# A change to a kernel

A Trainium2 kernel in raw Bass. Each change is traced through the code before it is run; then its result is given, and at the end why.

## The inputs

From the reference program:

~~~python
kernel_name = 'mk_metaformer_d1_conv_nchw512_r4_11ce72'
~~~

The reference program's inputs, by name, type and shape:

~~~text
x: float32 [4, 128, 16, 16]
L0_conv_gamma: float32 [128]
L0_conv_beta: float32 [128]
L0_conv_Wqkv: float32 [384, 128]
L0_conv_bqkv: float32 [384]
L0_conv_Wproj: float32 [128, 128]
L0_conv_bproj: float32 [128]
L0_ffn_qidx: int32 [128, 128]
L0_ffn_scales: float32 [1024]
L0_ffn_W: float32 [128, 128]
~~~

## The kernel

This version passes the check below. Lines that stand in the diff are not repeated here, as marked.

~~~python
from contextlib import ExitStack
import concourse.bass as bass
from concourse import mybir
ALU = mybir.AluOpType
ACT = mybir.ActivationFunctionType
AX_X = mybir.AxisListType.X
F32 = mybir.dt.float32
F32R = mybir.dt.float32r
I32 = mybir.dt.int32
NF4 = [-1.0, -0.6961928009986877, -0.5250730514526367, -0.39491748809814453, -0.28444138169288635,
       -0.18477343022823334, -0.09105003625154495, 0.0, 0.07958029955625534, 0.16093020141124725,
       0.24611230194568634, 0.33791524171829224, 0.44070982933044434, 0.5626170039176941,
       0.7229568362236023, 1.0]
NF4_BLOCK = 16
EPS_CHANNEL = 1e-6
EPS_ATTN = 1e-5
EPS_FFN = 1e-5
def metaformer_kernel(nc, x, gamma, beta, wqkv, bqkv, wproj, bproj, qidx, scales, wffn, out):
    B, C, HH, WW = x.shape
    T = HH * WW
    NH = 8
    D = C // NH
    P = 128
    NT = T // P
    TERMS = 4
    SROWS = TERMS * D
    MROWS = 2
# ... lines 28 to 39 stand in the diff
    col = lambda v: v.rearrange("(c a) -> c a", a=1)
    with ExitStack() as ctx:
        def sb(name, shape, dt=F32):
            return ctx.enter_context(nc.sbuf_tensor(name, shape, dt))
        def pb(name, shape):
            return ctx.enter_context(nc.psum_tensor(name, shape, F32))
        def sem(name):
            return ctx.enter_context(nc.semaphore(name))
        xs = sb("xs", [P, B, T])
# ... lines 49 to 65 stand in the diff
        st6 = sb("st6", [P, 2, B, NT, 6])
# ... lines 67 to 83 stand in the diff
        ot = sb("ot", [P, 2, T])
# ... lines 85 to 108 stand in the diff
        pe_s, ex_ok, pe_av, os_ok = sem("pe_s"), sem("ex_ok"), sem("pe_av"), sem("os_ok")
        pe_on, rden_ok, on_ok, pe_ot, ot_ok = (sem(n) for n in ("pe_on", "rden_ok", "on_ok", "pe_ot", "ot_ok"))
# ... lines 111 to 130 stand in the diff
                sp.wait_ge(res_ok, b + 1)
# ... lines 132 to 144 stand in the diff
                sp.dma_start(stk[SROWS:SROWS + MROWS, b, h0:h0 + GH, Q, :].bitcast(F32), mt[:, g % 2, :].bitcast(F32)).then_inc(m_in[g % 2], 16)
                if g == NGRP - 2:
                    store(0)
            for b in range(1, B):
                store(b)
# ... lines 150 to 208 stand in the diff
                act.activation(lnv[:, 0, b, :], mv[:, 0, b, :, 1], ACT.Ln, bias=eps1[:, 0:1], scale=1.0 + EPS_ATTN).then_inc(ln1, 1)
                act.wait_ge(ln1, b + 1)
                act.activation(rstd[:, 0, b, :], lnv[:, 0, b, :], ACT.Exp, scale=-0.5).then_inc(r1, 1)
            def affine(b):
# ... lines 213 to 279 stand in the diff
                for t in range(NT):
                    dve.wait_ge(bn, NT * b + t + 1)
                    dve.bn_aggr(mv[:, which, b, t, :], st6[:, which, b, t, :]).then_inc(mvs, 1)
# ... lines 283 to 390 stand in the diff
                pe.wait_ge(x_in[b], 16)
                for t in range(NT):
                    last = turn(front(b)[:, t * C:(t + 1) * C], xs[:, b, t * P:(t + 1) * P])
                last.then_inc(pe_xt, 1)
# ... lines 395 to 544 stand in the diff
_INS = ['x', 'L0_conv_gamma', 'L0_conv_beta', 'L0_conv_Wqkv', 'L0_conv_bqkv', 'L0_conv_Wproj', 'L0_conv_bproj',
        'L0_ffn_qidx', 'L0_ffn_scales', 'L0_ffn_W']
def kernel(**inputs):
    import numpy as _np
    import concourse.bacc as _bacc
    from concourse import mybir as _mybir
    from concourse.bass_utils import run_bass_kernel_spmd as _run
    nc = _bacc.Bacc("TRN2", target_bir_lowering=False, num_devices=1)
    arrays, args = {}, []
    for name in _INS:
        a = _np.ascontiguousarray(inputs[name])
        arrays[f"in_{name}_dram"] = a
        args.append(nc.dram_tensor(f"in_{name}_dram", a.shape, _mybir.dt.from_np(a.dtype), kind="ExternalInput").ap())
    shape = inputs['x'].shape
    out = nc.dram_tensor("out_0_dram", shape, _mybir.dt.float32, kind="ExternalOutput").ap()
    metaformer_kernel(nc, *args, out)
    r = _run(nc, [arrays], core_ids=[0])
    return r.results[0]["out_0_dram"]
~~~

## The check

Each version is built for the chip and then run in the instruction-level simulator with its race detector on. The run must end, and the outputs must be finite and agree with the reference within bounds. A version can fail by a data race, a semaphore race, a deadlock, NaN or inf, wrong values, a read of memory that it has not written, or a refusal by the build. The simulator fills memory that was never written with NaN and refuses most reads of bytes that still belong to an earlier tile.

## Change 1, to the kernel above

~~~diff
--- before.py
+++ after.py
@@ -28,12 +28,14 @@
     GH = 4
     NG = NH // GH
     NGRP = B * NG
-    UH = 2
-    NU = B * NH // UH
     NB = B * NH
-    LAG = 4
-    NE = 4
-    EW = UH * NT * T
+    NM, NX = 3, 2
+    EARLY = 2
+    LAG = 12
+    DVE_FROM = 2
+    MT_AT = 8
+    NM_STEP = 1
+    NE = 8
     assert C == P and NT == 2 and D == 16 and T == 256
     x_v = x.rearrange("b c h w -> b c (h w)")
     out_v = out.rearrange("b c h w -> b c (h w)")
@@ -49,17 +51,18 @@
         xb = sb("xb", [P, B, T])
         ident = sb("ident", [P, P])
         gcol, bcol, bpcol = sb("gcol", [P, 1]), sb("bcol", [P, 1]), sb("bpcol", [P, 1])
+        bvcol = sb("bvcol", [P, 1])
+        bpv = sb("bpv", [P, 1])
         bqk = sb("bqk", [P, 2])
-        bv = sb("bv", [P, NH, D])
         wqkv_n = sb("wqkv_n", [P, 3, C])
         wproj_n, wffn_n = sb("wproj_n", [P, C]), sb("wffn_n", [P, C])
         wqk_t = sb("wqk_t", [P, 2, D, NH])
         wv_t = sb("wv_t", [P, NH, D])
-        wproj_t, wffn_t = sb("wproj_t", [P, C]), sb("wffn_t", [P, C])
+        wx_t = sb("wx_t", [P, 2, C])
+        wproj_t, wffn_t = wx_t[:, 0, :], wx_t[:, 1, :]
         qidx_i, qidx_f = sb("qidx_i", [P, C], I32), sb("qidx_f", [P, C])
         scale_s = sb("scale_s", [P, C // NF4_BLOCK])
-        pick = sb("pick", [P, 2, C])
-        lora = sb("lora", [P, 2, C])
+        pick = sb("pick", [P, len(NF4), C])
         lora_s = sb("lora_s", [P, C // NF4_BLOCK, NF4_BLOCK])
         w2_t = sb("w2_t", [P, C])
         eps1, eps2 = sb("eps1", [P, 1]), sb("eps2", [P, 1])
@@ -67,17 +70,17 @@
         mv = sb("mv", [P, 2, B, NT, 2])
         lnv = sb("lnv", [P, 2, B, NT])
         rstd = sb("rstd", [P, 2, B, NT])
-        tn = sb("tn", [P, 2, NT, C])
-        tc = sb("tc", [P, 2, T])
+        tn = sb("tn", [P, B, NT, C])
+        tc = sb("tc", [P, B, T])
         KHI, KLO, QHI, QLO = range(4)
         hl = sb("hl", [P, B, 4, T], F32R)
         K, Q = 0, 1
-        stk = sb("stk", [SROWS + MROWS, B, NH, 2, T], F32R)
+        stk = sb("stk", [P, B, NH, 2, T], F32R)
         vp = sb("vp", [P, B, NT, NH, 32])
         mx = sb("mx", [P, 2, NT, GH])
         nm = sb("nm", [P, 2, NT, MROWS, GH], F32R)
         mt = sb("mt", [MROWS * GH, 2, T], F32R)
-        ex = sb("ex", [P, NE, UH, NT, T])
+        ex = sb("ex", [P, NE, NT, T])
         os_ = sb("os_", [P, 2, NG, T])
         rden = sb("rden", [P, 2, NT, NH])
         on = sb("on", [P, 2, NT, NH, D])
@@ -85,24 +88,27 @@
         t2n = sb("t2n", [P, 2, NT, C])
         t2c = sb("t2c", [P, 2, T])
         res = sb("res", [P, B, T])
-        SE = pb("SE", [P, 2, 2 * 512])
-        SM = pb("SM", [P, 2, 512])
+        SE = pb("SE", [P, NX, NT * T])
+        SM = pb("SM", [P, NM, NT * T])
         OB = pb("OB", [P, NG, T])
+        TA = pb("TA", [P, 512])
         TB = pb("TB", [P, 512])
         def front(b):
-            return SE[:, b // 2, (b % 2) * 512:(b % 2 + 1) * 512]
+            return (SE[:, 0, :], SE[:, 1, :], OB[:, :, :].rearrange("p g q -> p (g q)"), TA[:, :])[b]
+        def qk_bank(b):
+            return SM[:, b, :] if b < NM else TB[:, :]
         x_in = [sem(f"x_in{b}") for b in range(B)]
         wqkv_in, affine_in, bqk_in, bv_in = sem("wqkv_in"), sem("affine_in"), sem("bqk_in"), sem("bv_in")
         wproj_in, wffn_in, nf4_in, bproj_in = sem("wproj_in"), sem("wffn_in"), sem("nf4_in"), sem("bproj_in")
         ident_zero, ident_ok, eps_ok = sem("ident_zero"), sem("ident_ok"), sem("eps_ok")
-        ones_ok, vones_ok, xb_ok = sem("ones_ok"), sem("vones_ok"), sem("xb_ok")
+        fill_dve, fill_pool, pe_bpv, bpv_ok = sem("fill_dve"), sem("fill_pool"), sem("pe_bpv"), sem("bpv_ok")
+        vones_ok, xb_ok = sem("vones_ok"), sem("xb_ok")
         nf4_step, lora_ok = sem("nf4_step"), sem("lora_ok")
         pe_w, w_ok, pe_w2, w2_ok, pe_wx, wx_ok = (sem(n) for n in ("pe_w", "w_ok", "pe_w2", "w2_ok", "pe_wx", "wx_ok"))
         pe_xt, bn1, mv1, ln1, r1, tn_ok = (sem(n) for n in ("pe_xt", "bn1", "mv1", "ln1", "r1", "tn_ok"))
         pe_tc, tc_ok, pe_qk, hi_ok, lo_ok = (sem(n) for n in ("pe_tc", "tc_ok", "pe_qk", "hi_ok", "lo_ok"))
         pe_v, v_ok = sem("pe_v"), sem("v_ok")
-        stk_sp = [sem(f"stk_sp{b}") for b in range(B)]
-        stk_pool = [sem(f"stk_pool{b}") for b in range(B)]
+        stk_in = [sem(f"stk_in{b}") for b in range(B)]
         pe_max, max_ok, nmh_ok, nml_ok = sem("pe_max"), sem("max_ok"), sem("nmh_ok"), sem("nml_ok")
         pe_mt, mt_ok = sem("pe_mt"), sem("mt_ok")
         m_in = [sem("m_in0"), sem("m_in1")]
@@ -111,20 +117,48 @@
         pe_x1, bn2, mv2, ln2, r2, t2n_ok = (sem(n) for n in ("pe_x1", "bn2", "mv2", "ln2", "r2", "t2n_ok"))
         pe_t2, t2c_ok, pe_f, res_ok = (sem(n) for n in ("pe_t2", "t2c_ok", "pe_f", "res_ok"))
         stored = sem("stored")
-        def exp_unit(s):
-            return s - LAG if 0 <= s - LAG < NU else None
+        def max_head(s):
+            return s if s < NB else None
+        def exp_head(s):
+            return s - LAG if 0 <= s - LAG < NB else None
+        def group(s, first):
+            g, r = divmod(s - first, GH)
+            return g if r == 0 and 0 <= g < NGRP else None
+        def mt_group(s):
+            return group(s, MT_AT)
+        def nm_group(v, step):
+            return group(v, GH + NM_STEP * step)
         def av_group(s):
-            g, odd = divmod(s - LAG - 2, 2)
-            return g if not odd and 0 <= g < NGRP else None
-        def mt_group(s):
-            g, odd = divmod(s - 2, 2)
-            return g if not odd and 0 <= g < NGRP else None
-        def tail(s, k):
-            b, r = divmod(s - k - (LAG + 4), 2 * NG)
+            return group(s, LAG + GH + 1)
+        ON, OT, X1, LN2, T2, FFN = 1, 3, 5, 6, 8, 10
+        def tail(s, at):
+            b, r = divmod(s - at - (LAG + NH + 1), NH)
             return b if r == 0 and 0 <= b < B else None
-        STEPS = NU + LAG + 8
-        W2_STEP = LAG + 3
+        STEPS = NB + LAG + 1 + FFN + 1
+        W2_STEP = LAG + NH
         block = ctx.enter_context(nc.Block())
+        def keep_output(eng, copy, s):
+            g = av_group(s)
+            if g is not None and (g // NG >= DVE_FROM) == (eng is nc.vector):
+                b, gi = divmod(g, NG)
+                eng.wait_ge(pe_av, g + 1)
+                if b >= 2 and gi == 0:
+                    eng.wait_ge(pe_on, b - 1)
+                copy(os_[:, b % 2, gi, :], OB[:, gi, :]).then_inc(os_ok, 1)
+        def keep_ot(eng, copy, s):
+            b = tail(s, OT)
+            if b is not None and (b >= DVE_FROM) == (eng is nc.vector):
+                eng.wait_ge(pe_ot, b + 1)
+                if b >= 2:
+                    eng.wait_ge(pe_f, b - 1)
+                copy(ot[:, b % 2, :], TA[:, 0:T]).then_inc(ot_ok, 1)
+        def keep_t2(eng, copy, s):
+            b = tail(s, T2)
+            if b is not None and (b >= DVE_FROM) == (eng is nc.vector):
+                eng.wait_ge(pe_t2, b + 1)
+                if b >= 2:
+                    eng.wait_ge(pe_f, b - 1)
+                copy(t2c[:, b % 2, :], TB[:, 0:T]).then_inc(t2c_ok, 1)
         @block.sync
         def _(sp):
             def store(b):
@@ -132,13 +166,24 @@
                 sp.dma_start(out_v[b], res[:, b, :]).then_inc(stored, 16)
             sp.dma_start(xs[:, 0, :], x_v[0]).then_inc(x_in[0], 16)
             sp.dma_start(wqkv_n[:, :, :], wqkv.rearrange("(a p) c -> p a c", p=P)).then_inc(wqkv_in, 16)
-            for b in range(1, B):
-                sp.dma_start(xs[:, b, :], x_v[b]).then_inc(x_in[b], 16)
+            sp.dma_start(xs[:, 1, :], x_v[1]).then_inc(x_in[1], 16)
+            sp.dma_start(xs[:, 2, :], x_v[2]).then_inc(x_in[2], 16)
+            sp.dma_start(xs[:, 3, :], x_v[3]).then_inc(x_in[3], 16)
+            with nc.allow_non_contiguous_dma(reason="small vectors, one element per partition"):
+                for part in (1, 0):
+                    sp.dma_start(bqk[:, part:part + 1], bqkv.rearrange("(h p d a) -> p d h a", h=NH, p=3, a=1)[part]).then_inc(bqk_in, 16)
+            sp.dma_start(wproj_n[:, :], wproj).then_inc(wproj_in, 16)
+            sp.dma_start(wffn_n[:, :], wffn).then_inc(wffn_in, 16)
+            sp.dma_start(qidx_i[:, :], qidx).then_inc(nf4_in, 16)
+            sp.dma_start(scale_s[:, :], scales.rearrange("(o j) -> o j", o=P)).then_inc(nf4_in, 16)
             for b in range(B):
                 sp.wait_ge(hi_ok, 2 * b + 2)
-                sp.dma_start(stk[0:D, b, :, :, :].bitcast(F32), hl[:, b, KHI:QHI + 1:2, :].bitcast(F32)).then_inc(stk_sp[b], 16)
+                sp.dma_start(stk[0:D, b, :, :, :].bitcast(F32), hl[:, b, KHI:QHI + 1:2, :].bitcast(F32)).then_inc(stk_in[b], 16)
+                sp.wait_ge(lo_ok, 2 * b + 1)
+                sp.dma_start(stk[D:2 * D, b, :, :, :].bitcast(F32), hl[:, b, KLO:QHI + 1, :].bitcast(F32)).then_inc(stk_in[b], 16)
                 sp.wait_ge(lo_ok, 2 * b + 2)
-                sp.dma_start(stk[D:2 * D, b, :, :, :].bitcast(F32), hl[:, b, KLO:QHI + 1, :].bitcast(F32)).then_inc(stk_sp[b], 16)
+                sp.dma_start(stk[2 * D:3 * D, b, :, :, :].bitcast(F32), hl[:, b, KHI:QLO + 1:3, :].bitcast(F32)).then_inc(stk_in[b], 16)
+                sp.dma_start(stk[3 * D:4 * D, b, :, :, :].bitcast(F32), hl[:, b, KLO:QLO + 1:2, :].bitcast(F32)).then_inc(stk_in[b], 16)
             for g in range(NGRP):
                 b, h0 = g // NG, GH * (g % NG)
                 sp.wait_ge(mt_ok, g + 1)
@@ -150,59 +195,49 @@
             sp.wait_ge(stored, 16 * B)
         @block.gpsimd
         def _(pool):
-            with nc.allow_non_contiguous_dma(reason="small vector, one element per partition"):
-                for part in (0, 1):
-                    pool.dma_start(bqk[:, part:part + 1], bqkv.rearrange("(h p d a) -> p d h a", h=NH, p=3, a=1)[part]).then_inc(bqk_in, 16)
-                pool.dma_start(bpcol[:, :], col(bproj)).then_inc(bproj_in, 16)
             pool.memset(ident[:, :], 0.0).then_inc(ident_zero, 1)
             pool.wait_ge(ident_zero, 1)
             pool.affine_select(out=ident[:, :], in_=ident[:, :], compare_op=ALU.not_equal, fill=1.0, base=0,
                                pattern=[[-1, P]], channel_multiplier=1).then_inc(ident_ok, 1)
-            pool.dma_start(qidx_i[:, :], qidx).then_inc(nf4_in, 16)
-            pool.dma_start(scale_s[:, :], scales.rearrange("(o j) -> o j", o=P)).then_inc(nf4_in, 16)
+            def fill(b, part, value, n):
+                if n:
+                    pool.wait_ge(fill_pool, n)
+                pool.memset(stk[SROWS:P, b, :, part, :].bitcast(F32), value).then_inc(fill_pool, 1)
+            pool.wait_ge(ident_ok, 1)
+            fill(0, Q, 0.0, 0)
+            pool.wait_ge(fill_pool, 1)
             pool.memset(vp[:, :, :, :, D:32].rearrange("p b t h d -> p (b t h) d"), 1.0).then_inc(vones_ok, 1)
-            for b in range(B):
-                pool.wait_ge(hi_ok, 2 * b + 2)
-                pool.wait_ge(lo_ok, 2 * b + 2)
-                pool.dma_start(stk[2 * D:3 * D, b, :, :, :].bitcast(F32), hl[:, b, KHI:QLO + 1:3, :].bitcast(F32)).then_inc(stk_pool[b], 16)
-                pool.dma_start(stk[3 * D:4 * D, b, :, :, :].bitcast(F32), hl[:, b, KLO:QLO + 1:2, :].bitcast(F32)).then_inc(stk_pool[b], 16)
-                if b == 0:
-                    pool.wait_ge(vones_ok, 1)
-                    for c in range(B):
-                        if c:
-                            pool.wait_ge(ones_ok, c)
-                        pool.memset(stk[SROWS:SROWS + MROWS, c, :, K, :].bitcast(F32), 1.0).then_inc(ones_ok, 1)
-            pool.wait_ge(ones_ok, B)
+            with nc.allow_non_contiguous_dma(reason="small vectors, one element per partition"):
+                pool.dma_start(bvcol[:, :], bqkv.rearrange("(h p d a) -> p h d a", h=NH, p=3, a=1)[2]).then_inc(bv_in, 16)
+                pool.dma_start(bpcol[:, :], col(bproj)).then_inc(bproj_in, 16)
+            pool.wait_ge(vones_ok, 1)
+            for b in (1, 2):
+                fill(b, K, 1.0, 2 * b - 1)
+                fill(b, Q, 0.0, 2 * b)
+            pool.wait_ge(fill_pool, 5)
             pool.wait_ge(nf4_in, 32)
             pool.tensor_copy(qidx_f[:, :], qidx_i[:, :]).then_inc(nf4_step, 1)
             pool.wait_ge(nf4_step, 1)
-            n = 1
             for k, value in enumerate(NF4):
-                dst = lora[:, 0, :] if k == 0 else pick[:, k % 2, :]
-                pool.tensor_scalar(dst, qidx_f[:, :], float(k), value, ALU.is_equal, ALU.mult).then_inc(nf4_step, 1)
-                n += 1
+                pool.tensor_scalar(pick[:, k, :], qidx_f[:, :], float(k), value, ALU.is_equal, ALU.mult).then_inc(nf4_step, 1)
+            n, half = 1 + len(NF4), len(NF4) // 2
+            while half:
                 pool.wait_ge(nf4_step, n)
-                if k:
-                    pool.tensor_tensor(lora[:, k % 2, :], lora[:, (k - 1) % 2, :], dst, ALU.add).then_inc(nf4_step, 1)
-                    n += 1
-                    pool.wait_ge(nf4_step, n)
-            last = lora[:, (len(NF4) - 1) % 2, :].rearrange("o (j k) -> o j k", k=NF4_BLOCK)
-            pool.tensor_tensor(lora_s[:, :, :], last,
+                pool.tensor_tensor(pick[:, 0:half, :], pick[:, 0:half, :], pick[:, half:2 * half, :], ALU.add).then_inc(nf4_step, 1)
+                n, half = n + 1, half // 2
+            pool.wait_ge(nf4_step, n)
+            pool.tensor_tensor(lora_s[:, :, :], pick[:, 0, :].rearrange("o (j k) -> o j k", k=NF4_BLOCK),
                                scale_s[:, :].unsqueeze(2).to_broadcast([P, C // NF4_BLOCK, NF4_BLOCK]),
                                ALU.mult).then_inc(lora_ok, 1)
-            pool.wait_ge(bproj_in, 16)
-            for b in range(B):
-                pool.wait_ge(x_in[b], 16)
-                pool.tensor_scalar(xb[:, b, :], xs[:, b, :], bpcol[:, 0:1], None, ALU.add).then_inc(xb_ok, 1)
+            pool.wait_ge(lora_ok, 1)
+            fill(3, K, 1.0, 5)
+            fill(3, Q, 0.0, 6)
         @block.scalar
         def _(act):
+            act.preload_act_table_set("natural_log_exp_and_others")
             with nc.allow_non_contiguous_dma(reason="small vectors, one element per partition"):
                 act.dma_start(gcol[:, :], col(gamma)).then_inc(affine_in, 16)
                 act.dma_start(bcol[:, :], col(beta)).then_inc(affine_in, 16)
-            act.preload_act_table_set("natural_log_exp_and_others")
-            act.dma_start(bv[:, :, :], bqkv.rearrange("(h p d) -> p h d", h=NH, p=3)[2].partition_broadcast(P)).then_inc(bv_in, 16)
-            act.dma_start(wproj_n[:, :], wproj).then_inc(wproj_in, 16)
-            act.dma_start(wffn_n[:, :], wffn).then_inc(wffn_in, 16)
             act.wait_ge(eps_ok, 2)
             def norm1_rstd(b):
                 act.wait_ge(mv1, NT * (b + 1))
@@ -213,67 +248,74 @@
                 act.wait_ge(pe_tc, b + 1)
                 if b == 0:
                     act.wait_ge(affine_in, 32)
-                if b >= 2:
-                    act.wait_ge(pe_v, b - 1)
-                act.activation(tc[:, b % 2, :], front(b)[:, T:2 * T], ACT.Identity, bias=bcol[:, 0:1],
+                act.activation(tc[:, b, :], front(b)[:, T:2 * T], ACT.Identity, bias=bcol[:, 0:1],
                                scale=gcol[:, 0:1]).then_inc(tc_ok, 1)
             def split_hi(b):
                 act.wait_ge(pe_qk, b + 1)
                 if b == 0:
                     act.wait_ge(bqk_in, 32)
-                act.activation(hl[:, b, KHI, :], SM[:, b % 2, 0:T], ACT.Identity, bias=bqk[:, 1:2]).then_inc(hi_ok, 1)
-                act.activation(hl[:, b, QHI, :], SM[:, b % 2, T:2 * T], ACT.Identity, bias=bqk[:, 0:1]).then_inc(hi_ok, 1)
+                act.activation(hl[:, b, KHI, :], qk_bank(b)[:, 0:T], ACT.Identity, bias=bqk[:, 1:2]).then_inc(hi_ok, 1)
+                act.activation(hl[:, b, QHI, :], qk_bank(b)[:, T:2 * T], ACT.Identity, bias=bqk[:, 0:1]).then_inc(hi_ok, 1)
+            def keep_v(b):
+                act.wait_ge(pe_v, b + 1)
+                if b == 0:
+                    act.wait_ge(vones_ok, 1)
+                act.activation(vp[:, b, :, :, 0:D].rearrange("p t h d -> p (t h) d"),
+                               front(b)[:, 0:NT * C].rearrange("p (x d) -> p x d", d=D), ACT.Copy).then_inc(v_ok, 1)
             norm1_rstd(0)
             norm1_rstd(1)
             affine(0)
-            split_hi(0)
             norm1_rstd(2)
             affine(1)
-            split_hi(1)
+            split_hi(0)
             norm1_rstd(3)
             affine(2)
+            split_hi(1)
+            act.wait_ge(pe_wx, 1)
+            act.activation(wx_t[:, :, :].rearrange("c a o -> c (a o)"), TB[:, 0:2 * C], ACT.Copy).then_inc(wx_ok, 1)
+            affine(3)
+            keep_v(0)
             split_hi(2)
-            affine(3)
+            act.wait_ge(pe_bpv, 1)
+            act.wait_ge(bproj_in, 16)
+            act.activation(bpv[:, :], TB[:, 0:1], ACT.Identity, bias=bpcol[:, 0:1]).then_inc(bpv_ok, 1)
+            keep_v(1)
             split_hi(3)
-            act.wait_ge(pe_wx, 1)
-            act.activation(wproj_t[:, :], OB[:, 0, 0:C], ACT.Copy).then_inc(wx_ok, 1)
-            act.activation(wffn_t[:, :], OB[:, 0, C:2 * C], ACT.Copy).then_inc(wx_ok, 1)
+            keep_v(2)
+            keep_v(3)
+            act.wait_ge(bpv_ok, 1)
+            for b in range(B):
+                act.wait_ge(x_in[b], 16)
+                act.activation(xb[:, b, :], xs[:, b, :], ACT.Identity, bias=bpv[:, 0:1]).then_inc(xb_ok, 1)
+            copy = lambda dst, src: act.activation(dst, src, ACT.Copy)
             for s in range(STEPS):
-                u = exp_unit(s)
-                if u is not None:
-                    act.wait_ge(pe_s, u + 1)
-                    if u >= NE:
-                        act.wait_ge(pe_av, (u - NE) // 2 + 1)
-                    act.activation(ex[:, u % NE, :, :, :].rearrange("p h t q -> p (h t q)"), SE[:, u % 2, :], ACT.Exp,
-                                   scale=float(D) ** -0.5).then_inc(ex_ok, 1)
-                b = tail(s, 0)
-                if b is not None:
-                    act.wait_ge(pe_av, NG * (b + 1))
-                    if b >= 2:
-                        act.wait_ge(pe_on, b - 1)
-                    act.activation(os_[:, b % 2, :, :], OB[:, :, :], ACT.Copy).then_inc(os_ok, 1)
-                b = tail(s, 2)
-                if b is not None:
-                    act.wait_ge(pe_ot, b + 1)
-                    if b >= 2:
-                        act.wait_ge(pe_f, b - 1)
-                    act.activation(ot[:, b % 2, :], TB[:, 0:T], ACT.Copy).then_inc(ot_ok, 1)
-                b = tail(s, 3)
+                g = mt_group(s)
+                if g is not None:
+                    act.wait_ge(pe_mt, g + 1)
+                    if g >= 2:
+                        act.wait_ge(m_in[g % 2], 16 * (g // 2))
+                    act.activation(mt[:, g % 2, :], TA[0:MROWS * GH, 0:T], ACT.Copy).then_inc(mt_ok, 1)
+                b = tail(s, LN2)
                 if b is not None:
                     act.wait_ge(mv2, NT * (b + 1))
                     act.activation(lnv[:, 1, b, :], mv[:, 1, b, :, 1], ACT.Ln, bias=eps2[:, 0:1]).then_inc(ln2, 1)
                     act.wait_ge(ln2, b + 1)
                     act.activation(rstd[:, 1, b, :], lnv[:, 1, b, :], ACT.Exp, scale=-0.5).then_inc(r2, 1)
-                b = tail(s, 4)
-                if b is not None:
-                    act.wait_ge(pe_t2, b + 1)
-                    if b >= 2:
-                        act.wait_ge(pe_f, b - 1)
-                    act.activation(t2c[:, b % 2, :], TB[:, 0:T], ACT.Copy).then_inc(t2c_ok, 1)
+                v = exp_head(s)
+                if v is not None:
+                    act.wait_ge(pe_s, v + 1)
+                    if v >= NE:
+                        act.wait_ge(pe_av, (v - NE) // GH + 1)
+                    act.activation(ex[:, v % NE, :, :].rearrange("p t q -> p (t q)"), SE[:, v % NX, :], ACT.Exp,
+                                   scale=float(D) ** -0.5).then_inc(ex_ok, 1)
+                keep_output(act, copy, s)
+                keep_ot(act, copy, s)
+                keep_t2(act, copy, s)
         @block.vector
         def _(dve):
             dve.memset(eps1[:, :], EPS_ATTN * EPS_CHANNEL).then_inc(eps_ok, 1)
             dve.memset(eps2[:, :], EPS_FFN).then_inc(eps_ok, 1)
+            dve.memset(stk[SROWS:P, 0, :, K, :].bitcast(F32), 1.0).then_inc(fill_dve, 1)
             def stats(which, b, src, bn, mvs):
                 for t in range(NT):
                     dve.bn_stats(st6[:, which, b, t, :], src[:, t * C:(t + 1) * C]).then_inc(bn, 1)
@@ -283,108 +325,95 @@
             def normalize(which, b, dst, src, r, done):
                 dve.wait_ge(r, b + 1)
                 for t in range(NT):
-                    dve.tensor_scalar(dst[:, b % 2, t, :], src[:, t * C:(t + 1) * C], mv[:, which, b, t, 0:1],
+                    dve.tensor_scalar(dst[:, t, :], src[:, t * C:(t + 1) * C], mv[:, which, b, t, 0:1],
                                       rstd[:, which, b, t:t + 1], ALU.subtract, ALU.mult).then_inc(done, 1)
             def norm1_stats(b):
                 dve.wait_ge(pe_xt, b + 1)
                 stats(0, b, front(b), bn1, mv1)
             def norm1_apply(b):
-                if b >= 2:
-                    dve.wait_ge(pe_tc, b - 1)
-                normalize(0, b, tn, front(b), r1, tn_ok)
+                normalize(0, b, tn[:, b, :, :], front(b), r1, tn_ok)
             def split_lo(b):
                 dve.wait_ge(hi_ok, 2 * b + 2)
                 for i, (hi, lo) in enumerate(((KHI, KLO), (QHI, QLO))):
-                    dve.scalar_tensor_tensor(out=hl[:, b, lo, :], in0=SM[:, b % 2, i * T:(i + 1) * T],
+                    dve.scalar_tensor_tensor(out=hl[:, b, lo, :], in0=qk_bank(b)[:, i * T:(i + 1) * T],
                                              scalar=bqk[:, 1 - i:2 - i], in1=hl[:, b, hi, :].bitcast(F32),
                                              op0=ALU.add, op1=ALU.subtract).then_inc(lo_ok, 1)
-            def v_bias(b):
-                dve.wait_ge(pe_v, b + 1)
-                if b == 0:
-                    dve.wait_ge(bv_in, 16)
-                for t in range(NT):
-                    dve.tensor_tensor(vp[:, b, t, :, 0:D],
-                                      front(b)[:, t * C:(t + 1) * C].rearrange("p (h d) -> p h d", h=NH),
-                                      bv[:, :, :], ALU.add).then_inc(v_ok, 1)
-            def evac_mt(g):
-                dve.wait_ge(pe_mt, g + 1)
-                if g >= 2:
-                    dve.wait_ge(m_in[g % 2], 16 * (g // 2))
-                dve.tensor_copy(mt[:, g % 2, :], TB[0:MROWS * GH, 0:T]).then_inc(mt_ok, 1)
+            def maxima(s):
+                v = max_head(s)
+                if v is not None:
+                    g = v // GH
+                    dve.wait_ge(pe_max, v + 1)
+                    if g >= 2 and v % GH == 0:
+                        dve.wait_ge(nml_ok, g - 1)
+                    dve.tensor_reduce(mx[:, g % 2, :, v % GH], SM[:, v % NM, :].rearrange("p (t k) -> p t k", t=NT),
+                                      AX_X, ALU.max).then_inc(max_ok, 1)
+                g = nm_group(s, 0)
+                if g is not None:
+                    dve.wait_ge(max_ok, GH * (g + 1))
+                    if g >= 2:
+                        dve.wait_ge(pe_mt, g - 1)
+                    dve.tensor_scalar(nm[:, g % 2, :, 0, :], mx[:, g % 2, :, :], -1.0, None, ALU.mult).then_inc(nmh_ok, 1)
+                g = nm_group(s, 1)
+                if g is not None:
+                    dve.wait_ge(nmh_ok, g + 1)
+                    dve.scalar_tensor_tensor(out=nm[:, g % 2, :, 1, :], in0=mx[:, g % 2, :, :], scalar=-1.0,
+                                             in1=nm[:, g % 2, :, 0, :].bitcast(F32),
+                                             op0=ALU.mult, op1=ALU.subtract).then_inc(nml_ok, 1)
             norm1_stats(0)
             dve.wait_ge(pe_w, 1)
             wt = TB[:, 0:3 * C].rearrange("c (h p d) -> c p d h", h=NH, p=3)
             dve.tensor_copy(wqk_t[:, :, :, :], wt[:, 0:2]).then_inc(w_ok, 1)
+            norm1_stats(1)
+            norm1_apply(0)
             dve.tensor_copy(wv_t[:, :, :], TB[:, 0:3 * C].rearrange("c (h p d) -> c p h d", h=NH, p=3)[:, 2]).then_inc(w_ok, 1)
-            norm1_apply(0)
-            norm1_stats(1)
+            norm1_stats(2)
             norm1_apply(1)
+            norm1_stats(3)
+            norm1_apply(2)
             split_lo(0)
-            norm1_stats(2)
-            norm1_apply(2)
-            v_bias(0)
+            norm1_apply(3)
             split_lo(1)
-            norm1_stats(3)
-            norm1_apply(3)
-            v_bias(1)
             split_lo(2)
-            v_bias(2)
+            for s in range(EARLY):
+                maxima(s)
             split_lo(3)
-            v_bias(3)
             for s in range(STEPS):
-                for v in (2 * s, 2 * s + 1):
-                    if v >= NB:
-                        break
-                    g = v // GH
-                    dve.wait_ge(pe_max, v + 1)
-                    if g >= 2 and v % GH == 0:
-                        dve.wait_ge(nml_ok, g - 1)
-                    dve.tensor_reduce(mx[:, g % 2, :, v % GH], SM[:, v % 2, :].rearrange("p (t k) -> p t k", t=NT),
-                                      AX_X, ALU.max).then_inc(max_ok, 1)
-                    if v % GH == GH - 1:
-                        dve.wait_ge(max_ok, v + 1)
-                        if g >= 2:
-                            dve.wait_ge(pe_mt, g - 1)
-                        m = mx[:, g % 2, :, :]
-                        hi, lo = nm[:, g % 2, :, 0, :], nm[:, g % 2, :, 1, :]
-                        dve.tensor_scalar(hi, m, -1.0, None, ALU.mult).then_inc(nmh_ok, 1)
-                        dve.wait_ge(nmh_ok, g + 1)
-                        dve.scalar_tensor_tensor(out=lo, in0=m, scalar=-1.0, in1=hi.bitcast(F32),
-                                                 op0=ALU.mult, op1=ALU.subtract).then_inc(nml_ok, 1)
-                    if v % 2 == 0 and mt_group(s) is not None:
-                        evac_mt(mt_group(s))
-                if 2 * s >= NB and mt_group(s) is not None:
-                    evac_mt(mt_group(s))
+                if s >= EARLY:
+                    maxima(s)
                 if s == W2_STEP:
                     dve.wait_ge(pe_w2, 1)
                     dve.tensor_copy(w2_t[:, :], TB[:, 0:C]).then_inc(w2_ok, 1)
-                b = tail(s, 5)
+                keep_output(dve, dve.tensor_copy, s)
+                keep_ot(dve, dve.tensor_copy, s)
+                keep_t2(dve, dve.tensor_copy, s)
+                b = tail(s, FFN)
                 if b is not None:
                     dve.wait_ge(pe_f, b + 1)
                     dve.wait_ge(xb_ok, b + 1)
                     dve.tensor_tensor(res[:, b, :], TB[:, 0:T], xb[:, b, :], ALU.add).then_inc(res_ok, 1)
-                b = tail(s, 1)
-                if b is not None:
-                    o = TB[:, :].rearrange("p (t h e) -> p t h e", t=NT, h=NH)
+                b = tail(s, ON)
+                if b is not None:
+                    o = TA[:, :].rearrange("p (x e) -> p x e", e=32)
+                    den = rden[:, b % 2, :, :].rearrange("p t h -> p (t h)")
                     dve.wait_ge(pe_on, b + 1)
-                    dve.reciprocal(rden[:, b % 2, :, :], o[:, :, :, D]).then_inc(rden_ok, 1)
+                    dve.reciprocal(den, o[:, :, D]).then_inc(rden_ok, 1)
                     dve.wait_ge(rden_ok, b + 1)
-                    for t in range(NT):
-                        dve.tensor_tensor(on[:, b % 2, t, :, :], o[:, t, :, 0:D],
-                                          rden[:, b % 2, t, :].unsqueeze(2).to_broadcast([P, NH, D]),
-                                          ALU.mult).then_inc(on_ok, 1)
-                b = tail(s, 3)
+                    dve.tensor_tensor(on[:, b % 2, :, :, :].rearrange("p t h d -> p (t h) d"), o[:, :, 0:D],
+                                      den.unsqueeze(2).to_broadcast([P, NT * NH, D]), ALU.mult).then_inc(on_ok, 1)
+                b = tail(s, X1)
                 if b is not None:
                     dve.wait_ge(pe_x1, b + 1)
                     stats(1, b, TB, bn2, mv2)
-                    normalize(1, b, t2n, TB, r2, t2n_ok)
+                b = tail(s, LN2)
+                if b is not None:
+                    normalize(1, b, t2n[:, b % 2, :, :], TB, r2, t2n_ok)
         @block.tensor
         def _(pe):
-            free_tb = []
-            def take_tb(sem_, value):
-                if free_tb:
-                    pe.wait_ge(*free_tb.pop())
-                free_tb.append((sem_, value))
+            free = {}
+            def take(bank, sem_, value):
+                if bank.name in free:
+                    pe.wait_ge(*free[bank.name])
+                free[bank.name] = (sem_, value)
             def turn(dst, src):
                 return pe.transpose(dst, src, ident[:, :])
             def x_turn(b):
@@ -395,150 +424,167 @@
             def t_turn(b):
                 pe.wait_ge(tn_ok, NT * (b + 1))
                 for t in range(NT):
-                    last = turn(front(b)[:, T + t * P:T + (t + 1) * P], tn[:, b % 2, t, :])
+                    last = turn(front(b)[:, T + t * P:T + (t + 1) * P], tn[:, b, t, :])
                 last.then_inc(pe_tc, 1)
             def project(b):
                 pe.wait_ge(tc_ok, b + 1)
                 if b == 0:
                     pe.wait_ge(w_ok, 2)
-                if b >= 2:
-                    pe.wait_ge(lo_ok, 2 * (b - 1))
+                if b == NM:
+                    take(TB, lo_ok, 2 * B)
                 for i, part in enumerate((1, 0)):
-                    last = pe.matmul(SM[:, b % 2, i * T:(i + 1) * T],
-                                     wqk_t[:, part, :, :].rearrange("c d h -> c (d h)"), tc[:, b % 2, :],
+                    last = pe.matmul(qk_bank(b)[:, i * T:(i + 1) * T],
+                                     wqk_t[:, part, :, :].rearrange("c d h -> c (d h)"), tc[:, b, :],
                                      start=True, stop=True)
                 last.then_inc(pe_qk, 1)
-                for t in range(NT):
-                    last = pe.matmul(front(b)[:, t * C:(t + 1) * C], tc[:, b % 2, t * P:(t + 1) * P],
+            def values_of(b):
+                if b == B - 1:
+                    take(TA, v_ok, B)
+                for t in range(NT):
+                    last = pe.matmul(front(b)[:, t * C:(t + 1) * C], tc[:, b, t * P:(t + 1) * P],
                                      wv_t[:, :, :].rearrange("c h d -> c (h d)"), start=True, stop=True)
                 last.then_inc(pe_v, 1)
+            def keep_warm(n, dst):
+                for _ in range(n):
+                    turn(dst, ident[:, :])
+            def max_scores(v):
+                b, h = divmod(v, NH)
+                if v < NM:
+                    pe.wait_ge(lo_ok, 2 * (v + 1))
+                else:
+                    pe.wait_ge(max_ok, v - NM + 1)
+                if h == 0:
+                    pe.wait_ge(stk_in[b], 16 * TERMS)
+                    pe.wait_ge(fill_dve, 1)
+                    pe.wait_ge(fill_pool, 2 * b + 1)
+                for t in range(NT):
+                    last = pe.matmul(SM[:, v % NM, t * T:(t + 1) * T], stk[:, b, h, Q, t * P:(t + 1) * P],
+                                     stk[:, b, h, K, :], start=True, stop=True)
+                last.then_inc(pe_max, 1)
             pe.wait_ge(ident_ok, 1)
+            keep_warm(9, SM[:, 2, 0:P])
             x_turn(0)
             pe.wait_ge(wqkv_in, 16)
-            take_tb(w_ok, 2)
+            take(TB, w_ok, 2)
             for a in range(3):
                 last = turn(TB[:, a * C:(a + 1) * C], wqkv_n[:, a, :])
             last.then_inc(pe_w, 1)
             x_turn(1)
+            keep_warm(3, SM[:, 2, 0:P])
+            x_turn(2)
             t_turn(0)
-            x_turn(2)
+            keep_warm(1, SM[:, 2, 0:P])
             x_turn(3)
             project(0)
             t_turn(1)
+            values_of(0)
             project(1)
             t_turn(2)
-            project(2)
-            t_turn(3)
-            project(3)
             pe.wait_ge(wproj_in, 16)
             pe.wait_ge(wffn_in, 16)
-            turn(OB[:, 0, 0:C], wproj_n[:, :])
-            turn(OB[:, 0, C:2 * C], wffn_n[:, :]).then_inc(pe_wx, 1)
-            def max_scores(v):
+            take(TB, wx_ok, 1)
+            turn(TB[:, 0:C], wproj_n[:, :])
+            turn(TB[:, C:2 * C], wffn_n[:, :]).then_inc(pe_wx, 1)
+            project(2)
+            values_of(1)
+            t_turn(3)
+            pe.wait_ge(wx_ok, 1)
+            pe.wait_ge(bv_in, 16)
+            take(TB, bpv_ok, 1)
+            pe.matmul(TB[:, 0:1], wproj_t, bvcol[:, 0:1], start=True, stop=True).then_inc(pe_bpv, 1)
+            max_scores(0)
+            project(3)
+            max_scores(1)
+            values_of(2)
+            values_of(3)
+            def exp_scores(v):
                 b, h = divmod(v, NH)
-                if v < 2:
-                    pe.wait_ge(lo_ok, 2 * B)
+                if v < NX:
+                    pe.wait_ge(v_ok, v + 1)
                 else:
-                    pe.wait_ge(max_ok, v - 1)
-                if h == 0:
-                    pe.wait_ge(stk_sp[b], 32)
-                    pe.wait_ge(stk_pool[b], 32)
-                for t in range(NT):
-                    last = pe.matmul(SM[:, v % 2, t * T:(t + 1) * T], stk[0:SROWS, b, h, Q, t * P:(t + 1) * P],
-                                     stk[0:SROWS, b, h, K, :], start=True, stop=True)
-                last.then_inc(pe_max, 1)
-            def exp_scores(u):
-                b, h0 = divmod(UH * u, NH)
-                if u < 2:
-                    pe.wait_ge(v_ok, 2 * NT * (u + 1))
-                else:
-                    pe.wait_ge(ex_ok, u - 1)
-                if u == 0:
-                    pe.wait_ge(ones_ok, B)
-                g = UH * u // GH
-                pe.wait_ge(m_in[g % 2], 16 * (g // 2 + 1))
-                for i in range(UH):
-                    for t in range(NT):
-                        last = pe.matmul(SE[:, u % 2, (i * NT + t) * T:(i * NT + t + 1) * T],
-                                         stk[:, b, h0 + i, K, t * P:(t + 1) * P], stk[:, b, h0 + i, Q, :],
-                                         start=True, stop=True)
+                    pe.wait_ge(ex_ok, v - NX + 1)
+                if v % GH == 0:
+                    g = v // GH
+                    pe.wait_ge(m_in[g % 2], 16 * (g // 2 + 1))
+                for t in range(NT):
+                    last = pe.matmul(SE[:, v % NX, t * T:(t + 1) * T], stk[:, b, h, K, t * P:(t + 1) * P],
+                                     stk[:, b, h, Q, :], start=True, stop=True)
                 last.then_inc(pe_s, 1)
             def values(g):
                 b, gi = divmod(g, NG)
-                pe.wait_ge(ex_ok, 2 * g + 2)
+                pe.wait_ge(ex_ok, GH * (g + 1))
                 if g == 0:
-                    pe.wait_ge(vones_ok, 1)
-                    pe.wait_ge(v_ok, NT * B)
-                    pe.wait_ge(wx_ok, 2)
-                if gi == 0 and b:
-                    pe.wait_ge(os_ok, b)
+                    pe.wait_ge(v_ok, B)
+                if g:
+                    pe.wait_ge(os_ok, g)
                 for t in range(NT):
                     for i in range(GH):
-                        u = 2 * g + i // UH
                         last = pe.matmul(OB[32 * i:32 * i + 32, gi, :], vp[:, b, t, GH * gi + i, :],
-                                         ex[:, u % NE, i % UH, t, :], start=(t == 0), stop=(t == NT - 1))
+                                         ex[:, (GH * g + i) % NE, t, :], start=(t == 0), stop=(t == NT - 1))
                 last.then_inc(pe_av, 1)
             for s in range(STEPS):
-                if 2 * s < NB:
-                    max_scores(2 * s)
                 g = mt_group(s)
                 if g is not None:
                     pe.wait_ge(nml_ok, g + 1)
-                    take_tb(mt_ok, g + 1)
+                    take(TA, mt_ok, g + 1)
                     for t in range(NT):
-                        last = turn(TB[0:MROWS * GH, t * P:(t + 1) * P],
+                        last = turn(TA[0:MROWS * GH, t * P:(t + 1) * P],
                                     nm[:, g % 2, t, :, :].rearrange("p s h -> p (s h)").bitcast(F32))
                     last.then_inc(pe_mt, 1)
-                if 2 * s < NB:
-                    max_scores(2 * s + 1)
-                if exp_unit(s) is not None:
-                    exp_scores(exp_unit(s))
+                if s >= EARLY and max_head(s) is not None:
+                    max_scores(max_head(s))
+                if s < LAG:
+                    if s == 0:
+                        pe.wait_ge(v_ok, NX)
+                    keep_warm(1, SE[:, 1, 0:P])
+                if exp_head(s) is not None:
+                    exp_scores(exp_head(s))
                 if av_group(s) is not None:
                     values(av_group(s))
                 if s == W2_STEP:
                     pe.wait_ge(lora_ok, 1)
-                    take_tb(w2_ok, 1)
-                    pe.matmul(TB[:, 0:C], lora_s[:, :, :].rearrange("o j k -> o (j k)"), wffn_t[:, :],
+                    take(TB, w2_ok, 1)
+                    pe.matmul(TB[:, 0:C], lora_s[:, :, :].rearrange("o j k -> o (j k)"), wffn_t,
                               start=True, stop=True).then_inc(pe_w2, 1)
-                b = tail(s, 5)
+                b = tail(s, FFN)
                 if b is not None:
                     pe.wait_ge(t2c_ok, b + 1)
                     if b == 0:
                         pe.wait_ge(w2_ok, 1)
-                    take_tb(res_ok, b + 1)
+                    take(TB, res_ok, b + 1)
                     pe.matmul(TB[:, 0:T], w2_t[:, :], t2c[:, b % 2, :], start=True, stop=False)
-                    pe.matmul(TB[:, 0:T], wproj_t[:, :], ot[:, b % 2, :], start=False, stop=True).then_inc(pe_f, 1)
-                b = tail(s, 1)
-                if b is not None:
-                    pe.wait_ge(os_ok, b + 1)
-                    take_tb(on_ok, NT * (b + 1))
+                    pe.matmul(TB[:, 0:T], wproj_t, ot[:, b % 2, :], start=False, stop=True).then_inc(pe_f, 1)
+                b = tail(s, ON)
+                if b is not None:
+                    pe.wait_ge(os_ok, NG * (b + 1))
+                    take(TA, on_ok, b + 1)
                     for t in range(NT):
                         for gi in range(NG):
-                            last = turn(TB[:, (t * NG + gi) * P:(t * NG + gi + 1) * P],
+                            last = turn(TA[:, (t * NG + gi) * P:(t * NG + gi + 1) * P],
                                         os_[:, b % 2, gi, t * P:(t + 1) * P])
                     last.then_inc(pe_on, 1)
-                b = tail(s, 2)
-                if b is not None:
-                    pe.wait_ge(on_ok, NT * (b + 1))
-                    take_tb(ot_ok, b + 1)
+                b = tail(s, OT)
+                if b is not None:
+                    pe.wait_ge(on_ok, b + 1)
+                    take(TA, ot_ok, b + 1)
                     for t in range(NT):
-                        last = turn(TB[:, t * P:(t + 1) * P], on[:, b % 2, t, :, :].rearrange("p h d -> p (h d)"))
+                        last = turn(TA[:, t * P:(t + 1) * P], on[:, b % 2, t, :, :].rearrange("p h d -> p (h d)"))
                     last.then_inc(pe_ot, 1)
-                b = tail(s, 3)
+                b = tail(s, X1)
                 if b is not None:
                     pe.wait_ge(ot_ok, b + 1)
                     pe.wait_ge(xb_ok, b + 1)
-                    take_tb(t2n_ok, NT * (b + 1))
+                    take(TB, t2n_ok, NT * (b + 1))
                     for t in range(NT):
-                        pe.matmul(TB[:, t * C:(t + 1) * C], ot[:, b % 2, t * P:(t + 1) * P], wproj_t[:, :],
-                                  start=True, stop=False)
-                        last = pe.matmul(TB[:, t * C:(t + 1) * C], xb[:, b, t * P:(t + 1) * P], ident[:, :],
+                        pe.matmul(TB[:, t * C:(t + 1) * C], xb[:, b, t * P:(t + 1) * P], ident[:, :],
+                                  is_transpose=True, start=True, stop=False)
+                        last = pe.matmul(TB[:, t * C:(t + 1) * C], ot[:, b % 2, t * P:(t + 1) * P], wproj_t,
                                          start=False, stop=True)
                     last.then_inc(pe_x1, 1)
-                b = tail(s, 4)
+                b = tail(s, T2)
                 if b is not None:
                     pe.wait_ge(t2n_ok, NT * (b + 1))
-                    take_tb(t2c_ok, b + 1)
+                    take(TB, t2c_ok, b + 1)
                     for t in range(NT):
                         last = turn(TB[:, t * P:(t + 1) * P], t2n[:, b % 2, t, :])
                     last.then_inc(pe_t2, 1)
~~~

### Trace

1. The hunks, in order.
 - Constants: one-head steps, NM=3, NX=2, EARLY=2, LAG=12, MT_AT=8, NE=8.
 - SBUF: `bvcol`, `bpv`, `wx_t`, 16-deep `pick`, per-b `tn` and `tc`, 128-row `stk`, per-head `ex`.
 - PSUM: `SE`, `SM`, `OB`, `TA`, `TB`, with `front(b)` and `qk_bank(b)`.
 - Semaphores: `fill_dve`, `fill_pool`, `pe_bpv`, `bpv_ok`, `stk_in[b]`.
 - Helpers: step functions, and `keep_output`, `keep_ot`, `keep_t2` shared by ACT and DVE.
 - SP: takes more loads and all `stk` copies.
 - Pool: fills and an add tree.
 - ACT: `keep_v`, `wx_t`, `bpv`, `xb`, `mt`.
 - DVE: `maxima`, a one-piece `on`, split X1/LN2.
 - PE: `take` per bank, `keep_warm`, a new prologue order, X1 opening with a transpose.

2. Space. SE is 2 banks, SM 3, OB (2·256 fp32) 1, TA 1, TB 1, which makes 8 of 8. In SBUF `ex` stays at 16 KiB per partition, `stk` keeps 64 KiB, and `pick` with `lora` goes from 2 KiB to 8 KiB. That growth is small.

3. Rows 64 to 127 of `stk`: are all written before the 128-row matmuls? DVE writes K of b=0. Pool's counts are (0,Q)→1, (1,K)→2, (1,Q)→3, (2,·)→5, (3,·)→7. `pe.wait_ge(fill_dve, 1)` covers K of b=0 and `pe.wait_ge(fill_pool, 2 * b + 1)` asks for 1, 3, 5, 7, so both fills of each b are done. In `max_scores` the rows give 0·1 = 0. Rows 64 and 65 of Q receive the maxima by `m_in` only after `pe_max`, `max_ok`, `nml_ok`, `pe_mt` and `mt_ok` of that group, so its four heads have already been read. In `exp_scores` rows 66 on still give zero.

4. `stk_in[b]`: four DMAs give 64, and the wait is `16 * TERMS` = 64, so no partial count can meet it. The slices are 0,2 / 1,2 / 0,3 / 1,3, the four hi/lo products. The second needs KLO, first of the pair in `split_lo`, covered by `2 * b + 1`.

5. Prologue deadlock, run by hand.
 - ACT's `affine(0)` needs `t_turn(0)`, which needs `norm1_apply(0)`, issued after stats 1; r1 is there.
 - PE's `project(0)` needs w_ok 2, the DVE copy after apply 0.
 - `affine(1)` needs `t_turn(1)`, after `x_turn(3)` and `project(0)`.
 - `norm1_rstd(3)` needs stats 3, which DVE runs after apply 1.
 - `affine(2)` follows `t_turn(2)`, which follows `project(1)` with tc_ok 2.
 - `pe_wx` needs only TB's w_ok 2.
 - `affine(3)` needs apply 3, behind `split_lo(0)`, which needs `split_hi(0)`, already issued.
 - `project(3)` takes TB after bpv_ok, which ACT reaches after `split_hi(2)`; `project(2)` precedes.
 - `max_scores(1)` wants lo_ok 4, and `split_lo(1)` stands before `maxima(0)`.
 - `split_lo(3)` needs `split_hi(3)`, whose PE work is ahead.
 No cycle appears.

6. Bank reuse in the prologue. `t_turn(b)` writes the second half of front(b) after tn_ok, so DVE has finished the first half. `values_of(b)` follows `project(b)`, which waited on tc_ok. SE is then rewritten after v_ok: `keep_warm` into SE[:,1] waits v_ok 2, and exp heads 0 and 1 wait 1 and 2. OB waits v_ok 4 at g=0. TA carries `(v_ok, B)` into the first mt. SM bank v<3 waits `lo_ok` 2(v+1), and later v waits `max_ok` v−2. No two engines meet in a bank here.

7. Main loop counts. Group 0: nm at s=4 and 5, mt at s=8, exp at 12. Head 8 rewrites mx slot 0 after nml_ok 1. Group 2's nm at s=12 waits pe_mt 1 (s=8). Exp head 8 at s=20 waits pe_av 1, from s=17, for slot 0. The last exp head, 31, is at s=43; its pe_av wait is 23//4+1 = 6, from s=37. `values(g)` waits os_ok g, so one OB half is never copied while the other is written.

8. TA: at s=24 PE does mt g=4 (waiting on_ok 1) and then OT b=0 (waiting mt_ok 5). ACT does mt before `keep_ot` in that step, so the order agrees. TB for b=0: W2 20, X1 26, T2 29, FFN 31, then X1 b=1 at 34 waiting res_ok 1. The last FFN is at 31+24 = 55, and STEPS = 56.

9. Two engines raising `os_ok`, `ot_ok` and `t2c_ok`: can a wait be met by the wrong one? DVE's first os_ok, for g=4, follows pe_av 5, which waited os_ok 4. For ot_ok, X1 of b=1 waited 2 before pe_ot 3. For t2c_ok, FFN of b=1 waited 2. The increments are serial. The selection `eng is nc.vector` needs the block argument to be that object; the printed lines do not define it, and nothing shown contradicts it.

10. `m_in`: ACT's mt for g≥2 waits 16·(g//2) before DMA g can be issued, so DMAs of one parity never overlap. SP parks in `store(0)` before issuing g=7; res_ok 1 comes at s=31, while g=7's data is wanted at s=40. No hang.

11. Values. The V bias leaves `vp` and returns as Wproj·bv + bproj in `bpv`. Softmax weights sum to one after the division by column D, so this is exact algebra, and both X1 and the final add use `xb`. `bvcol` is laid out h·D+d, matching `wproj_t` rows. The pick tree waits 17, 18, 19, 20, then 21, matching 1+16+4 increments; each add is one value plus zeros. The `on` view x = t·8+h agrees with `(t * NG + gi) * P` plus 32·i.

12. X1: does the matmul add onto the transpose? The Trainium skill's PSUM page says a 1- or 2-byte transpose never accumulates and may not set the written bits, but an fp32 transpose did set them. The operands are fp32, the transpose has `start=True`, and the matmul on the same columns adds. The second t's clear falls on finished columns of t=0. This closes for fp32.

13. Buffers of parity b%2. `ot` and `t2c` wait pe_f b−1, and `os_` waits pe_on b−1. `t2n` and `on` for b=2 follow pe_x1 3 and pe_on 3, later in PE order than pe_t2 1 and pe_ot 1, and the tensor engine page says MATMULs complete in program order. `mt` waits m_in. ACT writes and DVE rewrites are linked through PE.

14. Weighing. No fault was met. The riskiest new access is the X1 matmul accumulating onto a transposed `xb` in TB; the line that closes it is `is_transpose=True, start=True, stop=False` on fp32 operands, followed by `start=False`. Next is the shared increments, closed by the PE waits of step 9. The forecast is a pass.

Verdict before the run: it passes the check (chance of passing: 83 in 100).

### Result

The version passed the check.

## Why change 1 passed

A near version failed with a data race:

~~~text
PsumBankConflict: PSUM bank conflict (core 0): Activation READ(OB) and the earlier PE WRITE(OB) both use PSUM bank 5, partitions 0-31, and nothing orders them: the earlier instruction is PE instruction #66 and engine Activation is only synchronized with PE instructions through #53.
Prior Instruction I-739 :  PE Matmult out=[dt.float32@OB_set+256:[[512, 128], [1, 128]]] in=[dt.float32@ident_set:[[128, 128], [1, 128]], dt.float32@ident_set:[[128, 128], [1, 128]]] start_tensor_calc=True stop_tensor_calc=True is_transpose=True tile_size=(128, 128) tile_position=(0, 0) 
[cut]
~~~

From that version to this one:

~~~diff
--- before.py
+++ after.py
@@ -439,4 +439,6 @@
                 last.then_inc(pe_qk, 1)
             def values_of(b):
+                if b == B - 1:
+                    take(TA, v_ok, B)
                 for t in range(NT):
                     last = pe.matmul(front(b)[:, t * C:(t + 1) * C], tc[:, b, t * P:(t + 1) * P],
@@ -514,6 +516,6 @@
                 if g == 0:
                     pe.wait_ge(v_ok, B)
-                if b:
-                    pe.wait_ge(os_ok, g - 1)
+                if g:
+                    pe.wait_ge(os_ok, g)
                 for t in range(NT):
                     for i in range(GH):
@@ -533,5 +535,7 @@
                     max_scores(max_head(s))
                 if s < LAG:
-                    keep_warm(1, OB[:, 1, 0:P])
+                    if s == 0:
+                        pe.wait_ge(v_ok, NX)
+                    keep_warm(1, SE[:, 1, 0:P])
                 if exp_head(s) is not None:
                     exp_scores(exp_head(s))
~~~

The easiest place to break was the warm-up transposes of the first twelve steps, which write PSUM while ACT is still draining the V projections.

The near version wrote `keep_warm(1, OB[:, 1, 0:P])` with no wait. `OB` is also `front(2)`, so `keep_v(2)` reads `front(b)[:, 0:NT * C]` from that bank. The furthest point of PE that ACT has then waited for is `pe_v` 3.

The message prints the PE write at `OB_set+256`, a transpose of `ident` by `ident`, and an Activation READ(OB) synchronized with PE only through #53. The printed part does not name the ACT instruction; `keep_v(2)` is the likely one. If #53 is the last matmul of `values_of(2)` and waits are not numbered, #66 is the warm-up of s=4.

Columns 0 to 255 are read and 256 to 383 are written, so no byte overlaps. The rule comes from the message, and the Trainium skill's PSUM page agrees: two engines must not be in one bank and 32-partition quadrant at once, whatever the columns.

This version waits `pe.wait_ge(v_ok, NX)` at s=0 and writes `SE[:, 1, 0:P]`. `v_ok` 2 means `keep_v(0)` and `keep_v(1)` have finished reading both SE banks. ACT next reads that bank for exp head 1 at s=13, after the last warm-up at s=11.

The trace in hindsight. Step 6 decided it: it tied `keep_warm` into SE[:,1] to `v_ok` 2 and OB to `v_ok` 4. Step 14 ranked X1 as the riskiest access, whereas the near run broke on the warm-up bank.

Step 5 is false in "`pe_wx` needs only TB's w_ok 2": PE also waits `wproj_in` 16 and `wffn_in` 16 there, and `t_turn(2)` stands before it. No cycle follows from that.

Step 9 left open whether the block argument is `nc.vector`. The pass settles it, since otherwise neither engine would copy for b of 2 and 3. The pass also supports step 12's accumulation onto an fp32 transpose in the simulator; on a chip it is not run.

To carry over. When filler transposes are aimed at a PSUM bank, check every other engine still reading any column of that bank under another name such as `front(b)`, and find the wait that shows those reads done.
